# A stack of attention, feed-forward and convolution stages over eight batches

A Trainium2 kernel in raw Bass, and a series of changes to it. Each change is traced through the code, then its result is given.

The kernel runs a list of stages, `plan`, over NB = 8 batches held in SBUF, with one program per engine: PE does matmuls and transposes into eight PSUM banks, ACT and DVE evacuate them and do the elementwise work, Pool computes powers and staging copies, and sync issues the DMAs. Each stage loops over the batches on the engines that work in it. Order between engines comes mostly from named semaphores whose thresholds `Val.at` computes as credit, plus increments of all earlier stages, plus `i` times the stage's count in `COUNTS`, plus `k`. In a `win` stage the sync engine copies half of `XH`, shifted by one token, into `HS` for the `mlp` stage to read. The last stage's batches are stored to `out` as their `xh_ready` counts are reached.

## The inputs

The reference program's inputs, by name, type and shape:

~~~text
L0_attn_a_x: float32 [8, 256, 128]
L0_attn_a_W_dq: float32 [32, 128]
L0_attn_a_W_uq: float32 [128, 32]
L0_attn_a_W_dkv: float32 [32, 128]
L0_attn_a_W_uk: float32 [128, 32]
L0_attn_a_W_uv: float32 [128, 32]
L0_attn_a_W_o: float32 [128, 128]
L0_attn_b_Wq: float32 [128, 128]
L0_attn_b_bq: float32 [128]
L0_attn_b_Wk: float32 [128, 128]
L0_attn_b_bk: float32 [128]
L0_attn_b_Wv: float32 [128, 128]
L0_attn_b_bv: float32 [128]
L0_attn_b_Wf: float32 [16, 128]
L0_attn_b_bf: float32 [16]
L0_attn_b_Wo: float32 [128, 128]
L0_attn_b_bo: float32 [128]
L0_ffn_w_gate: float32 [352, 128]
L0_ffn_w_up: float32 [352, 128]
L0_ffn_w_down: float32 [128, 352]
L1_attn_a_lmlg: float32 [128]
L1_attn_a_theta: float32 [128]
L1_attn_a_last_conv_init: float32 [128]
L1_attn_b_w_qkv: float32 [128, 3072]
L1_attn_b_w_gate: float32 [128, 1024]
L1_attn_b_w_out: float32 [1024, 128]
L1_ffn_wqkv: float32 [2, 128, 1536]
L1_ffn_q_scale: float32 [2, 64]
L1_ffn_k_scale: float32 [2, 64]
L1_ffn_wo: float32 [2, 512, 128]
L1_ffn_ln_g: float32 [2, 128]
L1_ffn_ln_b: float32 [2, 128]
L1_ffn_w1: float32 [2, 128, 682]
L1_ffn_b1: float32 [2, 682]
L1_ffn_w2: float32 [2, 341, 128]
L1_ffn_b2: float32 [2, 128]
~~~

## The kernel

This version passes the check below. Parts that the changes do not touch are left out, as marked.

~~~python
from contextlib import ExitStack
import numpy as np
import concourse.bass as bass
from concourse import mybir
F32 = mybir.dt.float32
BF16 = mybir.dt.bfloat16
U32 = mybir.dt.uint32
ALU = mybir.AluOpType
ACT = mybir.ActivationFunctionType
AX = mybir.AxisListType
P = 128
NB = 8
NT = 2
T = NT * P
C = 128
EPS = 1e-5
TWO_PI_HI = 6.28125
TWO_PI_LO = 2 * np.pi - TWO_PI_HI
N_SETUP = 31 + 7 + 6
N_SETUP_THETA = 29
PI_DOWN = 3.1415925
NEG = -1e30
AH, AHD, KVL, QL = 16, 8, 32, 32
FI = 352
NCH = 3
FBL = 16
WBL = 3 * NCH * P // FBL
CQ = 3 * C + 16
FH, FHD = 8, 64
F_UNITS = 6
HID = 341
FCH = 114
FROWS = [FCH, FCH, HID - 2 * FCH]
LH, LHD = 16, 64
GROUPS = LH // 2
A_UNITS = 12
WBANKS = [(0, 1, 2), (3, 6, 7)]
F_LAYOUT = []
# ... lines 39 to 41 left out
G_LAYOUT = [("wqkvG", 3 * LH * LHD), ("wgG", LH * LHD), ("woG", 8 * C)]
def pack_views(tensor, layout):
    views, at = {}, 0
    for name, n in layout:
        views[name] = tensor[:, at:at + n]
        at += n
    return views
STAGES = 8
STAGED = ("attn_a", "forget", "win", "lin")
def attn_unit(u, groups):
    if u < groups:
        return 0, [u + groups * n for n in range(4)], P
    v = u - groups
    j, n = v % groups, v // groups
    return 1, [j + groups * (2 * n), j + groups * (2 * n + 1)], T
COUNTS = {
# ... lines 58 to 69 left out
    "forget": {
        "dve_chain": 21, "var_ready": 1, "rstd_ready": 1, "xh_ready": 1,
        "stage_ready": 1, "xT_psum": 1, "xT_ready": 1, "c_proj": NT, "c_act": NT, "c_y": 1,
        "yT_psum": 1, "yT_ready": 1, "down_ready": 1, "down_used": 1,
    },
    "conv": {"dve_chain": 14, "var_ready": 1, "rstd_ready": 1, "xh_ready": 1},
    "win": {
        "dve_chain": 3, "stage_ready": 1, "xT_psum": 1, "xT_ready": 1, "qkv_ready": NT, "sq_ready": NT,
        "ssq_ready": NT, "inv_ready": NT, "rope_ready": NT, "rope_sum": NT, "qk_ready": NT,
        "qkT_psum": NT, "qkT_ready": NT, "s_ready": F_UNITS, "max_ready": F_UNITS, "exp_ready": F_UNITS,
        "pt_ready": F_UNITS, "pt_copied": F_UNITS, "pv_done": F_UNITS, "y_ready": NT,
        "yT_psum": NT, "yT_ready": NT, "down_ready": 1, "down_used": 1, "shift_done": 32,
    },
    "mlp": {
        "dve_chain": 9, "hvar_ready": 1, "hrstd_ready": 1, "hn_ready": 1, "xT_psum": 1, "xT_ready": 1,
        "ag_ready": NCH, "gelu_ready": NCH, "f_ready": NCH, "down_ready": 1, "down_used": 1,
    },
    "lin": {
        "dve_chain": 5 + 2 * GROUPS, "var_ready": 1, "rstd_ready": 1, "xh_ready": 1,
        "stage_ready": 1, "xT_psum": 1, "xT_ready": 1, "p_ready": 16, "p_used": 16, "phi_done": 8,
        "lin_s": LH, "lin_st": LH, "lin_av": GROUPS, "lin_y": GROUPS,
        "yT_psum": 4, "yT_ready": 4, "down_ready": 1, "down_used": 1,
    },
}
COUNTS["mlp_last"] = dict(COUNTS["mlp"], dve_chain=15, var_ready=1, rstd_ready=1, xh_ready=1)
PSUM_READ = {"norm0": [], "attn_a": ["exp_ready", "pt_copied", "misc_used", "o_used"],
             "ffn4": ["xT_ready", "hqT_ready", "h_ready", "down_used"],
             "forget": ["xT_ready", "c_act", "yT_ready", "down_used"], "conv": [],
             "win": ["exp_ready", "pt_copied", "y_ready", "yT_ready", "down_used"],
             "mlp": ["xT_ready", "f_ready", "down_used"], "mlp_last": ["xT_ready", "f_ready", "down_used"],
             "lin": ["lin_st", "lin_y", "yT_ready", "down_used"]}
ANNOUNCES = {"mlp": "down_used", "win": "down_used"}
CREDITS = {"xT_ready": 1, "misc_used": 1, "exp_ready": 4, "pt_ready": 2, "pt_copied": 2,
           "pv_done": 2, "o_used": 1, "h_ready": 2, "down_used": 1, "hqT_psum": 1,
           "shift_done": 16, "f_ready": 3, "p_used": 4, "phi_done": 2, "lin_st": 2, "lin_av": 2, "lin_y": 2}
NAMES = sorted({n for c in COUNTS.values() for n in c})
class Val:
    def __init__(self, sems, plan, at_stage):
        self.sems, self.counts = sems, COUNTS[plan[at_stage]]
        self.base = {n: CREDITS.get(n, 0) + NB * sum(COUNTS[k].get(n, 0) for k in plan[:at_stage])
                     for n in NAMES}
    def at(self, name, i, k):
        return i * self.counts.get(name, 0) + self.base[name] + k
    def before(self, name):
        return self.base[name]
class Chain:
    def __init__(self, eng, val, name, i):
        self.eng, self.val, self.name, self.i, self.n = eng, val, name, i, 0
    def mark(self, ins):
        self.n += 1
        ins.then_inc(self.val.sems[self.name], 1)
        return self.n
    def wait(self, n):
        self.eng.wait_ge(self.val.sems[self.name], self.val.at(self.name, self.i, n))
    def link(self, ins):
        self.wait(self.mark(ins))
    def close(self):
        want = self.val.counts.get(self.name, 0)
        assert self.n == want, (self.name, self.n, want)
def build(nc, x, out, consts, w, plan):
    with ExitStack() as ctx:
        def sb(name, shape, dt=F32):
            return ctx.enter_context(nc.sbuf_tensor(name, shape, dt))
        sems = {n: ctx.enter_context(nc.semaphore(n)) for n in NAMES}
        def sem(name):
            return ctx.enter_context(nc.semaphore(name))
        x_loaded, w_loaded, g_loaded, out_stored = sem("x_loaded"), sem("w_loaded"), sem("g_loaded"), sem("out_stored")
        setup_pe, setup_dve, setup_act, setup_pool = (sem("setup_pe"), sem("setup_dve"), sem("setup_act"), sem("setup_pool"))
        bank = [ctx.enter_context(nc.psum_tensor(f"bank{n}", [P, 512], F32)) for n in range(8)]
        def carve(name, members):
            size = max(sum(int(np.prod(shape)) for _, shape in alt) for alt in members)
            whole = sb(name, [P, size])
            views = {}
            for alt in members:
                at = 0
                for part, shape in alt:
                    n = int(np.prod(shape))
                    dims = " ".join("abcd"[:len(shape)])
                    views[part] = whole[:, at:at + n].rearrange(f"p ({dims}) -> p {dims}",
                                                                **dict(zip("abcd", shape)))
                    at += n
            return views
# ... lines 152 to 163 left out
        tmp |= carve("arena_conv", [[(n, [NT, C]) for n in ("cre", "cim", "s_re", "s_im", "m1", "m2", "m3", "m4")],
                                    [("gate", [NT, LH * LHD])]])
        tmp |= carve("arena_forget", [[("cE", [NT, 2 * C]), ("cR", [NT, 2 * C]), ("cQ", [NT, C]), ("yC", [NT, C])],
                                      [("gl", [NCH, T]), ("ff", [NCH, T])]])
        tmp |= carve("arena_history", [[("cK", [NB, NT, C]), ("cV", [NB, NT, C]), ("prod", [NB, NT * C])],
                                       [("packG", [w["packG"].shape[1]])]])
        X = sb("X", [P, NB, NT, C])
        XH = sb("XH", [P, NB, NT, C])
        stats = sb("stats", [P, NT, 6])
        mv = sb("mv", [P, NT, 2])
        var = sb("var", [P, NT])
        rstd = sb("rstd", [P, NT])
        hvar = sb("hvar", [P, NT])
        hrstd = sb("hrstd", [P, NT])
        scratch = sb("scratch", [P, 1])
        mhalf = sb("mhalf", [P, 32])
        xst = sb("xst", [P, NT, C])
        xT = sb("xT", [P, T])
        ident = sb("ident", [P, P])
        identb = sb("identb", [P, P], BF16)
        masks = tmp["masks"]
        maskb = sb("maskb", [P, 2, 512], BF16)
        blk = sb("blk", [P, AH])
        wuqT = sb("wuqT", [QL, C]); wdq = sb("wdq", [QL, C]); wuk = sb("wuk", [C, KVL])
        wdkvT4 = sb("wdkvT4", [C, 4, KVL]); wdkv = sb("wdkv", [KVL, C])
        wuv = sb("wuv", [C, KVL]); woTa = sb("woTa", [C, C])
# ... lines 190 to 233 left out
        HS = sb("HS", [P, NB, NT, C // 2])
# ... lines 235 to 242 left out
        ST = tmp["ST"]; rG4 = sb("rG4", [P, GROUPS, 4])
# ... lines 244 to 256 left out
        weight_loads += [(ident, consts["ident"]), (masks, consts["masks_a"]), (blk, consts["blk"]),
                        (wuqT, w["wuqT"]), (wdq, w["wdq"]), (wuk, w["wuk"]), (wdkv, w["wdkv"]),
                        (wuv, w["wuv"]), (woTa, w["woTa"])]
        weight_loads += [(wdkvT4[:, j, :], w["wdkvT"]) for j in range(4)]
        layer = [sum(k == "win" for k in plan[:n + 1]) % 2 ^ 1 for n in range(len(plan))]
        vals = [Val(sems, plan, n) for n in range(len(plan))]
        def credit(eng, *names):
            for n in names:
                eng.sem_inc(sems[n], CREDITS[n])
        block = ctx.enter_context(nc.Block())
        @block.sync
        def _(sp):
            credit(sp, "shift_done")
            sp.dma_start(X[:], x).then_inc(x_loaded, 16)
            sp.wait_ge(setup_pool, 1)
            for dst, src in weight_loads:
                sp.dma_start(dst[:] if not isinstance(dst, bass.AP) else dst, src).then_inc(w_loaded, 16)
            for n, kind in enumerate(plan):
                if kind == "conv":
                    sp.wait_ge(sems["xh_ready"], vals[n - 2].at("xh_ready", NB - 1, 1))
                    sp.dma_start(packG[:], w["packG"]).then_inc(g_loaded, 16)
                if not kind.startswith("win"):
                    continue
                v = vals[n]
                with sp.Fori(0, NB) as i:
                    sp.wait_ge(sems["shift_done"], v.at("shift_done", i, 0))
                    sp.wait_ge(sems["down_used"], v.at("down_used", i, 1))
                    sp.dma_start(HS[1:P, i], XH[0:P - 1, i, :, C // 2:C]).then_inc(sems["shift_done"], 16)
                    sp.dma_start(HS[0:1, i, 1], XH[P - 1:P, i, 0, C // 2:C]).then_inc(sems["shift_done"], 16)
            v = vals[-1]
            with sp.Fori(0, NB) as i:
                sp.wait_ge(sems["xh_ready"], v.at("xh_ready", i, 1))
                sp.dma_start(out[:, bass.ds(i, 1)], X[:, bass.ds(i, 1)]).then_inc(out_stored, 16)
            sp.wait_ge(out_stored, 16 * NB)
        @block.gpsimd
        def _(pool):
            pool.memset(wraw[:], 0.0).then_inc(setup_pool, 1)
            pool.memset(mhalf[:], -0.5).then_inc(setup_pool, 1)
            pool.memset(vaug[:], 1.0).then_inc(setup_pool, 1)
            pool.memset(hq[:], 0.0).then_inc(setup_pool, 1)
            pool.memset(ones1[:], 1.0).then_inc(setup_pool, 1)
            pool.memset(decay[:], 1.0).then_inc(setup_pool, 1)
            pool.memset(s_im[:], 0.0).then_inc(setup_pool, 1)
            pool.memset(HS[:], 0.0).then_inc(setup_pool, 1)
            pool.memset(hT[:], 0.0).then_inc(setup_pool, 1)
            pool.memset(vG[:], 1.0).then_inc(setup_pool, 1)
            pool.wait_ge(setup_pool, 10)
            for n, kind in enumerate(plan):
                v = vals[n]
                def rstd_of_batch(i):
                    pool.wait_ge(sems["var_ready"], v.at("var_ready", i, 1))
                    pool.tensor_tensor(rstd[:], var[:], mhalf[:, 0:NT], ALU.pow).then_inc(sems["rstd_ready"], 1)
                def stage_copy(i):
                    ready = ANNOUNCES.get(plan[n - 1], "xh_ready")
                    pool.wait_ge(sems[ready], vals[n - 1].at(ready, i, 1))
                    pool.wait_ge(sems["xT_ready"], v.at("xT_ready", i, 0))
                    pool.tensor_copy(xst[:], XH[:, i]).then_inc(sems["stage_ready"], 1)
                def rope_pool(i):
                    for t in range(NT):
                        pool.wait_ge(sems["ssq_ready"], v.at("ssq_ready", i, t + 1))
                        pool.tensor_tensor(inv[:, t, :, 0], ssq[:, t, :, 0], mhalf[:, 0:16], ALU.pow).then_inc(sems["inv_ready"], 1)
                        pool.wait_ge(sems["rope_ready"], v.at("rope_ready", i, t + 1))
                        pool.tensor_tensor(t1[:, t], t1[:, t], t2[:, t], ALU.add).then_inc(sems["rope_sum"], 1)
                with pool.Fori(0, NB) as i:
                    if kind in STAGED:
                        stage_copy(i)
                    if kind == "win":
                        rope_pool(i)
                    if kind.startswith("mlp"):
                        pool.wait_ge(sems["hvar_ready"], v.at("hvar_ready", i, 1))
                        pool.tensor_tensor(hrstd[:], hvar[:], mhalf[:, 0:NT], ALU.pow).then_inc(sems["hrstd_ready"], 1)
                    if kind not in ("win", "mlp"):
                        rstd_of_batch(i)
        @block.vector
        def _(dve):
            def settle():
                dve.memset(scratch[:], 0.0)
            def normalise(v, i, ch):
                settle()
                marks = [ch.mark(dve.bn_stats(stats[:, t], X[:, i, t])) for t in range(NT)]
                ch.wait(marks[-1])
                settle()
                for t in range(NT):
                    m = ch.mark(dve.bn_aggr(mv[:, t], stats[:, t]))
                ch.wait(m)
                dve.tensor_scalar(var[:], mv[:, :, 1], EPS, None, ALU.add).then_inc(sems["var_ready"], 1)
                dve.wait_ge(sems["rstd_ready"], v.at("rstd_ready", i, 1))
                ch.mark(dve.tensor_scalar(XH[:, i, 0], X[:, i, 0], mv[:, 0, 0:1], rstd[:, 0:1], ALU.subtract, ALU.mult))
                dve.tensor_scalar(XH[:, i, 1], X[:, i, 1], mv[:, 1, 0:1], rstd[:, 1:2], ALU.subtract,
                                  ALU.mult).then_inc(sems["xh_ready"], 1)
            def attn_max(v, i, u, heads, keys, out_):
                dve.wait_ge(sems["s_ready"], v.at("s_ready", i, u + 1))
                dve.tensor_reduce(out_[:, u, 0:heads], bank[u % 4][:].rearrange("p (h k) -> p h k", k=keys),
                                  AX.X, ALU.max, negate=True).then_inc(sems["max_ready"], 1)
            def attn_copy(v, i, u):
                dve.wait_ge(sems["pt_ready"], v.at("pt_ready", i, u + 1))
                dve.wait_ge(sems["pv_done"], v.at("pv_done", i, u - 1))
                dve.tensor_copy(probT[:, u % 2], bank[4 + u % 2][:]).then_inc(sems["pt_copied"], 1)
# ... lines 355 to 373 left out
                def blocks(a):
                    return a.rearrange("p (n k) -> p n k", k=FBL)
# ... lines 376 to 393 left out
            def residual(v, i, ch, src):
                dve.wait_ge(sems["down_ready"], v.at("down_ready", i, 1))
                dve.tensor_tensor(X[:, i].rearrange("p t c -> p (t c)"), X[:, i].rearrange("p t c -> p (t c)"),
                                  src, ALU.add).then_inc(sems["down_used"], 1)
                dve.wait_ge(sems["down_used"], v.at("down_used", i, 1))
                normalise(v, i, ch)
            def ffn4_x(v, i, vin):
                ch = Chain(dve, v, "quant_chain", i)
                dve.wait_ge(sems["xh_ready"], vin.at("xh_ready", i, 1))
                dve.wait_ge(sems["xT_ready"], v.at("xT_ready", i, 0))
                quantise([xq[:].rearrange("p (n k) -> p n k", k=FBL)], XH[:, i].rearrange("p t c -> p (t c)"),
                         NT * C // FBL, ch.link).then_inc(sems["xq_ready"], 1)
                ch.close()
# ... lines 407 to 444 left out
            def conv_step(v, i, vin):
                dve.wait_ge(sems["xh_ready"], vin.at("xh_ready", i, 1))
                ch = Chain(dve, v, "dve_chain", i)
                ch.mark(dve.tensor_tensor(m1[:], cre[:], s_re[:], ALU.mult))
# ... lines 449 to 458 left out
            def rope_half(bk, kind_, l, t, lo):
# ... lines 460 to 465 left out
                return ins
            def win(v, i, l):
                ch = Chain(dve, v, "dve_chain", i)
                for t in range(NT):
                    bq, bk = bank[WBANKS[t][0]], bank[WBANKS[t][1]]
                    dve.wait_ge(sems["sq_ready"], v.at("sq_ready", i, t + 1))
                    ch.link(dve.tensor_reduce(ssq[:, t], sq[:, t].rearrange("p (h d) -> p h d", d=FHD), AX.X, ALU.add))
                    dve.tensor_scalar(ssq[:, t], ssq[:, t], 1e-24, None, ALU.max).then_inc(sems["ssq_ready"], 1)
                    for m, bk_ in enumerate((bq, bk)):
                        dve.tensor_tensor(t1[:, t, 512 * m:512 * m + 512].rearrange("p (h d) -> p h d", d=FHD),
                                          bk_[:].rearrange("p (h d) -> p h d", d=FHD),
                                          rope[:, l, t, 2 * m:2 * m + 1].broadcast_to([P, FH, FHD]), ALU.mult)
                    rope_half(bq, 1, l, t, 0)
                    rope_half(bk, 3, l, t, 512).then_inc(sems["rope_ready"], 1)
                for t in range(NT):
                    dve.wait_ge(sems["inv_ready"], v.at("inv_ready", i, t + 1))
                    dve.wait_ge(sems["rope_sum"], v.at("rope_sum", i, t + 1))
                    dve.tensor_tensor(qk[:, t].rearrange("p (h d) -> p h d", d=FHD), t1[:, t].rearrange("p (h d) -> p h d", d=FHD),
                                      inv[:, t].broadcast_to([P, 16, FHD]), ALU.mult).then_inc(sems["qk_ready"], 1)
                for s in range(F_UNITS + 2):
                    if s < F_UNITS:
                        _, heads, keys = attn_unit(s, 2)
                        attn_max(v, i, s, len(heads), keys, nmaxF)
                    if s >= 2:
                        attn_copy(v, i, s - 2)
                dve.wait_ge(sems["pv_done"], v.at("pv_done", i, F_UNITS))
                ch.link(dve.reciprocal(rdenF[:], denF[:]))
                for t in range(NT):
                    dve.tensor_tensor(yF[:, t].rearrange("p (h d) -> p h d", d=FHD), bank[6 + t][:].rearrange("p (h d) -> p h d", d=FHD),
                                      rdenF[:, t].broadcast_to([P, FH, FHD]), ALU.mult).then_inc(sems["y_ready"], 1)
                dve.wait_ge(sems["down_ready"], v.at("down_ready", i, 1))
                dve.tensor_tensor(XH[:, i].rearrange("p t c -> p (t c)"), XH[:, i].rearrange("p t c -> p (t c)"),
                                  bank[0][:, 0:T], ALU.add).then_inc(sems["down_used"], 1)
                ch.close()
            def mlp(v, i, l, vin, last):
                ch = Chain(dve, v, "dve_chain", i)
                dve.wait_ge(sems["shift_done"], vin.at("shift_done", i, 32))
                dve.wait_ge(sems["down_used"], vin.at("down_used", i, 1))
                settle()
                for t in range(NT):
                    ch.mark(dve.bn_stats(stats2[:, t, 0], XH[:, i, t, 0:64]))
                    ch.mark(dve.bn_stats(stats2[:, t, 1], HS[:, i, t]))
                ch.wait(ch.n)
                settle()
                for t in range(NT):
                    ch.mark(dve.bn_aggr(mv[:, t], stats2[:, t].rearrange("p a b -> p (a b)")))
                ch.wait(ch.n)
                dve.tensor_scalar(hvar[:], mv[:, :, 1], EPS, None, ALU.add).then_inc(sems["hvar_ready"], 1)
                dve.wait_ge(sems["hrstd_ready"], v.at("hrstd_ready", i, 1))
                dve.wait_ge(sems["xT_ready"], v.at("xT_ready", i, 0))
                for t in range(NT):
                    ch.mark(dve.tensor_scalar(hn[:, t, 0:64], XH[:, i, t, 0:64], mv[:, t, 0:1], hrstd[:, t:t + 1], ALU.subtract, ALU.mult))
                    ins = dve.tensor_scalar(hn[:, t, 64:128], HS[:, i, t], mv[:, t, 0:1], hrstd[:, t:t + 1], ALU.subtract, ALU.mult)
                    if t == 0:
                        ch.mark(ins)
                ins.then_inc(sems["hn_ready"], 1)
                for c in range(NCH):
                    n = FROWS[c]
                    dve.wait_ge(sems["gelu_ready"], v.at("gelu_ready", i, c + 1))
                    dve.scalar_tensor_tensor(ff[0:n, c], bank[c][0:n, 0:T], b1s[0:n, l, c:c + 1], gl[0:n, c], ALU.add,
                                             ALU.mult).then_inc(sems["f_ready"], 1)
                dve.wait_ge(sems["down_ready"], v.at("down_ready", i, 1))
                dve.tensor_tensor(XH[:, i].rearrange("p t c -> p (t c)"), XH[:, i].rearrange("p t c -> p (t c)"),
                                  bank[3][:, 0:T], ALU.add).then_inc(sems["down_used"], 1)
                if last:
                    dve.wait_ge(sems["down_used"], v.at("down_used", i, 1))
# ... lines 532 to 534 left out
            def lin(v, i):
                ch = Chain(dve, v, "dve_chain", i)
                for n in range(8):
                    dve.wait_ge(sems["p_used"], v.at("p_used", i, n + 1))
                    dst = (QT, KT)[n // 4][:, 2 * (n % 4):2 * (n % 4) + 2]
                    dve.scalar_tensor_tensor(dst, eG[:, n % 2].rearrange("p (h c) -> p h c", h=2), 1.0,
                                             rG[:, n % 2].rearrange("p (h c) -> p h c", h=2), ALU.min, ALU.add).then_inc(sems["phi_done"], 1)
                for s in range(LH + 4):
                    if s < LH:
                        dve.wait_ge(sems["lin_s"], v.at("lin_s", i, s + 1))
                        dve.wait_ge(sems["lin_av"], v.at("lin_av", i, s // 2 - 1))
                        dve.tensor_tensor(ST[:, s % 4], bank[4 + s % 2][:, 0:3 * P], maskG[:], ALU.mult).then_inc(sems["lin_st"], 1)
                    if s >= 4 and s % 2 == 0:
                        g = (s - 4) // 2
                        dve.wait_ge(sems["lin_av"], v.at("lin_av", i, g + 1))
                        if g == 0:
                            dve.wait_ge(sems["p_used"], v.at("p_used", i, 16))
                        o = bank[6 + g % 2][:, 0:260].rearrange("p (c d) -> p c d", d=LHD + 1)
                        ch.link(dve.tensor_scalar(rG4[:, g], o[:, :, LHD], 1e-6, None, ALU.add))
                        ch.link(dve.reciprocal(rG4[:, g], rG4[:, g]))
                        for c in range(4):
                            hh, t = 2 * g + c // 2, c % 2
                            cols = slice(LHD * hh, LHD * hh + LHD)
                            ins = dve.scalar_tensor_tensor(yG[:, t, cols], o[:, c, 0:LHD], rG4[:, g, c:c + 1], gate[:, t, cols],
                                                           ALU.mult, ALU.mult)
                        ins.then_inc(sems["lin_y"], 1)
                residual(v, i, ch, bank[4][:, 0:T])
                ch.close()
            dve.wait_ge(w_loaded, 16 * len(weight_loads))
            dve.tensor_copy(identb[:], ident[:]).then_inc(setup_dve, 1)
            dve.tensor_copy(maskb[:], masks[:]).then_inc(setup_dve, 1)
# ... lines 566 to 572 left out
            dve.wait_ge(setup_pe, 3)
            dve.tensor_scalar(qproj[:], bank[2][:], float(AHD) ** -0.5, None, ALU.mult).then_inc(setup_dve, 1)
            dve.wait_ge(setup_pe, 4)
            dve.tensor_copy(ve[:], bank[3][0:KVL, 0:C]).then_inc(setup_dve, 1)
            dve.wait_ge(setup_pe, 5)
            dve.tensor_copy(vproj[:], bank[4][:, 0:C]).then_inc(setup_dve, 1)
            dve.wait_ge(setup_pool, 10)
            def slink(ins):
                slink.n += 1
                ins.then_inc(setup_dve, 1)
                dve.wait_ge(setup_dve, slink.n)
# ... lines 584 to 612 left out
            credit(dve, "pt_copied", "o_used", "h_ready", "down_used", "f_ready", "phi_done", "lin_st", "lin_y")
            dve.wait_ge(x_loaded, 16)
            for n, kind in enumerate(plan):
                v = vals[n]
# ... lines 617 to 619 left out
                    def ffn4_batch(i, last):
                        ch = Chain(dve, v, "dve_chain", i)
                        ffn4_h(v, i, ch)
                        if not last:
                            ffn4_x(v, i + 1, vin)
                        residual(v, i, ch, bank[7][:, 0:T])
                        ch.close()
# ... lines 627 to 657 left out
        def _(act):
            credit(act, "xT_ready", "misc_used", "exp_ready")
            def take(v, i, k, dst, src):
                act.wait_ge(sems["misc_ready"], v.at("misc_ready", i, k))
                act.activation(dst, src, ACT.Copy).then_inc(sems["misc_used"], 1)
            def take_xT(v, i, src):
                act.wait_ge(sems["xT_psum"], v.at("xT_psum", i, 1))
                act.activation(xT[:], src[:, 0:T], ACT.Copy).then_inc(sems["xT_ready"], 1)
            def attn_a(v, i):
                take_xT(v, i, bank[6])
# ... lines 668 to 688 left out
            def forget_act(v, s):
                take_xT(v, s, bank[6])
                for t in range(NT):
                    act.wait_ge(sems["c_proj"], v.at("c_proj", s, t + 1))
                    if s:
                        act.wait_ge(sems["c_y"], v.at("c_y", s, 0))
                    act.activation(cE[:, t], bank[t][:, 0:2 * C], ACT.Exp)
                    act.activation(cR[:, t], bank[t][:, 0:2 * C], ACT.Relu)
                    act.activation(cV[:, s, t], bank[t][:, 2 * C:3 * C], ACT.Copy)
                    act.activation(cEf[:, t], bank[t][:, 3 * C:CQ], ACT.Exp, scale=-1.0).then_inc(sems["c_act"], 1)
                act.wait_ge(sems["yT_psum"], v.at("yT_psum", s, 1))
                act.activation(yT[:], bank[2][:, 0:T], ACT.Copy).then_inc(sems["yT_ready"], 1)
            def win(v, i):
                act.wait_ge(sems["xT_psum"], v.at("xT_psum", i, 1))
                act.activation(hT[0:64, :], bank[4][0:64, 0:T], ACT.Copy)
                act.activation(hT[64:128, 1:T], bank[4][64:128, 0:T - 1], ACT.Copy).then_inc(sems["xT_ready"], 1)
                for t in range(NT):
                    bq, bk, bv = (bank[n] for n in WBANKS[t])
                    act.wait_ge(sems["qkv_ready"], v.at("qkv_ready", i, t + 1))
                    act.activation(sq[:, t, 0:512], bq[:], ACT.Square)
                    act.activation(sq[:, t, 512:1024], bk[:], ACT.Square)
                    act.activation(vF[:, t], bv[:], ACT.Copy).then_inc(sems["sq_ready"], 1)
                for t in range(NT):
                    act.wait_ge(sems["qkT_psum"], v.at("qkT_psum", i, t + 1))
                    act.activation(qTF[:, :, t * P:(t + 1) * P], bank[4][:].rearrange("p (h c) -> p h c", c=P), ACT.Copy)
                    act.activation(kTF[:, :, t * P:(t + 1) * P], bank[5][:].rearrange("p (h c) -> p h c", c=P),
                                   ACT.Copy).then_inc(sems["qkT_ready"], 1)
                for u in range(F_UNITS):
                    t, heads, keys = attn_unit(u, 2)
                    act.wait_ge(sems["max_ready"], v.at("max_ready", i, u + 1))
                    act.wait_ge(sems["pt_ready"], v.at("pt_ready", i, u - 1))
                    for n, hh in enumerate(heads):
                        ins = act.activation(prob[:, u % 2, n * keys:(n + 1) * keys], bank[u % 4][:, n * keys:(n + 1) * keys],
                                             ACT.Exp, bias=nmaxF[:, u, n:n + 1], accum_out=denF[:, t, hh])
                    ins.then_inc(sems["exp_ready"], 1)
                for t in range(NT):
                    act.wait_ge(sems["yT_psum"], v.at("yT_psum", i, t + 1))
                    act.activation(yTF[:, t].rearrange("p c k -> p (c k)"), bank[4 + t][:], ACT.Copy).then_inc(sems["yT_ready"], 1)
            def mlp(v, i, l):
                take_xT(v, i, bank[4])
                for c in range(NCH):
                    n = FROWS[c]
                    act.wait_ge(sems["ag_ready"], v.at("ag_ready", i, c + 1))
                    act.activation(gl[0:n, c], bank[c][0:n, T:2 * T], ACT.Gelu, bias=b1s[0:n, l, 3 + c:4 + c]).then_inc(sems["gelu_ready"], 1)
            def lin(v, i):
                take_xT(v, i, bank[6])
                for n in range(16):
                    b = bank[n % 4]
                    act.wait_ge(sems["p_ready"], v.at("p_ready", i, n + 1))
                    if n < 8:
                        act.wait_ge(sems["phi_done"], v.at("phi_done", i, n - 1))
                        act.activation(eG[:, n % 2], b[:], ACT.Exp)
                        ins = act.activation(rG[:, n % 2], b[:], ACT.Relu)
                    elif n < 12:
                        t, m = (n - 8) // 2, n % 2
                        ins = act.activation(vG[:, t, 8 * m:8 * m + 8, 0:LHD], b[:].rearrange("p (h d) -> p h d", d=LHD), ACT.Copy)
                    else:
                        t, m = (n - 12) // 2, n % 2
                        ins = act.activation(gate[:, t, 512 * m:512 * m + 512], b[:], ACT.Sigmoid)
                    ins.then_inc(sems["p_used"], 1)
                for b in range(4):
                    act.wait_ge(sems["yT_psum"], v.at("yT_psum", i, b + 1))
                    act.activation(yTG[:, b // 2, 4 * (b % 2):4 * (b % 2) + 4], bank[b][:].rearrange("p (c k) -> p c k", k=P),
                                   ACT.Copy).then_inc(sems["yT_ready"], 1)
            credit(act, "p_used")
            act.wait_ge(setup_pool, 10)
            act.wait_ge(w_loaded, 16 * len(weight_loads))
            act.activation(lg[:], lg[:], ACT.Exp).then_inc(setup_act, 1)
            act.wait_ge(setup_act, 1)
            act.activation(gam[:], lg[:], ACT.Exp, scale=-1.0).then_inc(setup_act, 1)
            act.wait_ge(setup_dve, N_SETUP_THETA)
            act.activation(sn[:], rr[:], ACT.Sin).then_inc(setup_act, 1)
            act.activation(cs[:], aa[:], ACT.Sin).then_inc(setup_act, 1)
            for n, kind in enumerate(plan):
                v = vals[n]
                if kind == "attn_a":
                    with act.Fori(0, NB) as i:
                        attn_a(v, i)
                if kind == "ffn4":
                    with act.Fori(0, NB) as i:
                        ffn4(v, i)
                if kind == "forget":
                    for s in range(NB):
                        forget_act(v, s)
                if kind == "win":
                    with act.Fori(0, NB) as i:
                        win(v, i)
                if kind.startswith("mlp"):
                    with act.Fori(0, NB) as i:
                        mlp(v, i, layer[n])
                if kind == "lin":
                    with act.Fori(0, NB) as i:
                        lin(v, i)
        @block.tensor
        def _(pe):
            pe.wait_ge(w_loaded, 16 * len(weight_loads))
            pe.matmul(bank[0][:, 0:C], wuqT[:], wdq[:], start=True, stop=True).then_inc(setup_pe, 1)
            pe.wait_ge(setup_dve, 3)
# ... lines 787 to 806 left out
            def attention(v, i, units, groups, mask, scores, values):
                for s in range(units + 3):
# ... lines 809 to 824 left out
                    if s >= 3:
# ... lines 826 to 833 left out
                        ins.then_inc(sems["pv_done"], 1)
            def win(v, i, l):
                transpose_stage(v, i, bank[4])
                pe.wait_ge(sems["down_used"], v.at("down_used", i, 0))
                for t in range(NT):
                    for m in range(3):
                        ins = pe.matmul(bank[WBANKS[t][m]][:], hT[:, t * P:(t + 1) * P], f_at[f"wqkv{l}"][:, 512 * m:512 * m + 512],
                                        start=True, stop=True)
                    ins.then_inc(sems["qkv_ready"], 1)
                for t in range(NT):
                    pe.wait_ge(sems["qk_ready"], v.at("qk_ready", i, t + 1))
                    if t:
                        pe.wait_ge(sems["qkT_ready"], v.at("qkT_ready", i, t))
                    for c in range(8):
                        ins = pe.transpose(bank[4 + c // 4][:, (c % 4) * P:(c % 4 + 1) * P], qk[:, t, c * P:(c + 1) * P], ident[:])
                    ins.then_inc(sems["qkT_psum"], 1)
                pe.wait_ge(sems["qkT_ready"], v.at("qkT_ready", i, NT))
                def scores(h, t, keys):
                    rows_ = slice(64 * (h % 2), 64 * (h % 2) + 64)
                    return qTF[rows_, h // 2, t * P:(t + 1) * P], kTF[rows_, h // 2, 0:keys]
                def values(h, t, kt, u, n):
                    return bank[6 + t][:, h * FHD:(h + 1) * FHD], vF[:, kt, h * FHD:(h + 1) * FHD], u in (0, 2) and n == 0
                attention(v, i, F_UNITS, 2, maskFb, scores, values)
                for t in range(NT):
                    pe.wait_ge(sems["y_ready"], v.at("y_ready", i, t + 1))
                    for c in range(4):
                        ins = pe.transpose(bank[4 + t][:, c * P:(c + 1) * P], yF[:, t, c * P:(c + 1) * P], ident[:])
                    ins.then_inc(sems["yT_psum"], 1)
                for t in range(NT):
                    pe.wait_ge(sems["yT_ready"], v.at("yT_ready", i, t + 1))
                    for c in range(4):
                        ins = pe.matmul(bank[0][:, t * P:(t + 1) * P], yTF[:, t, c], f_at[f"wo{l}"][:, c * C:(c + 1) * C],
                                        start=(c == 0), stop=(c == 3))
                ins.then_inc(sems["down_ready"], 1)
            def mlp(v, i, l):
                pe.wait_ge(sems["hn_ready"], v.at("hn_ready", i, 1))
                pe.transpose(bank[4][:, 0:P], hn[:, 0], ident[:])
                pe.transpose(bank[4][:, P:T], hn[:, 1], ident[:]).then_inc(sems["xT_psum"], 1)
                pe.wait_ge(sems["xT_ready"], v.at("xT_ready", i, 1))
                for c in range(NCH):
                    n = FROWS[c]
                    pe.wait_ge(sems["f_ready"], v.at("f_ready", i, c - 2))
                    for m in range(2):
                        lo = HID * m + FCH * c
                        ins = pe.matmul(bank[c][0:n, m * T:(m + 1) * T], w1s[:, l, lo:lo + n], xT[:], start=True, stop=True)
                    ins.then_inc(sems["ag_ready"], 1)
                pe.wait_ge(sems["down_used"], v.at("down_used", i, 0))
                pe.wait_ge(sems["f_ready"], v.at("f_ready", i, NCH))
                for t in range(NT):
                    pe.matmul(bank[3][:, t * P:(t + 1) * P], ones1[:], f_at[f"b2_{l}"][0:1, :], start=True, stop=False)
# ... lines 884 to 888 left out
            def lin(v, i):
                transpose_stage(v, i, bank[6])
                wg, wq_ = g_at["wgG"], g_at["wqkvG"]
                for n in range(16):
                    pe.wait_ge(sems["p_used"], v.at("p_used", i, n - 3))
                    if n < 8:
                        for m in range(2):
# ... lines 896 to 901 left out
                    ins.then_inc(sems["p_ready"], 1)
                pe.wait_ge(sems["phi_done"], v.at("phi_done", i, 8))
                pe.wait_ge(sems["p_used"], v.at("p_used", i, 12))
                pe.wait_ge(sems["down_used"], v.at("down_used", i, 0))
                for s in range(LH + 2):
                    if s < LH:
                        rows_ = slice(64 * (s % 2), 64 * (s % 2) + 64)
                        q, k = QT[rows_, s // 2], KT[rows_, s // 2]
                        b = bank[4 + s % 2]
                        pe.wait_ge(sems["lin_st"], v.at("lin_st", i, s - 1))
                        pe.matmul(b[:, 0:T], k[:, 0:P], q, start=True, stop=True)
                        pe.matmul(b[:, T:T + P], k[:, P:T], q[:, P:T], start=True, stop=True).then_inc(sems["lin_s"], 1)
                    if s >= 3 and s % 2 == 1:
                        g = (s - 3) // 2
                        pe.wait_ge(sems["lin_st"], v.at("lin_st", i, 2 * g + 2))
                        pe.wait_ge(sems["lin_y"], v.at("lin_y", i, g - 1))
                        for m in range(2):
                            h = 2 * g + m
# ... lines 920 to 924 left out
                            ins = pe.matmul(o[:, c + 65:c + 130], a[:, T:T + P], vG[:, 1, h], start=False, stop=True, skip_group_check=True)
                        ins.then_inc(sems["lin_av"], 1)
                pe.wait_ge(sems["lin_y"], v.at("lin_y", i, GROUPS))
                for b in range(4):
                    for c in range(4):
# ... lines 930 to 938 left out
            def ffn4(v, i):
                pe.wait_ge(sems["xq_ready"], v.at("xq_ready", i, 1))
                pe.transpose(bank[4][:, 0:P], xq[:, 0:P], ident[:])
                pe.transpose(bank[4][:, P:T], xq[:, P:T], ident[:]).then_inc(sems["xT_psum"], 1)
                pe.wait_ge(sems["xT_ready"], v.at("xT_ready", i, 1))
                for t in range(NT):
                    pe.wait_ge(sems["h_ready"], v.at("h_ready", i, t - 1))
# ... lines 946 to 977 left out
            def taken(v, i, k):
                pe.wait_ge(sems["misc_used"], v.at("misc_used", i, k))
            def transpose_stage(v, i, dst):
                pe.wait_ge(sems["stage_ready"], v.at("stage_ready", i, 1))
                pe.transpose(dst[:, 0:P], xst[:, 0], ident[:])
                pe.transpose(dst[:, P:T], xst[:, 1], ident[:]).then_inc(sems["xT_psum"], 1)
                pe.wait_ge(sems["xT_ready"], v.at("xT_ready", i, 1))
            def attn_a(v, i):
                taken(v, i, 0)
# ... lines 987 to 999 left out
                def scores(h, t, keys):
                    rows_ = slice(32 * (h % 4), 32 * (h % 4) + 32)
                    return qT[rows_, h // 4, t * P:(t + 1) * P], ckvT[rows_, 0:keys]
                def values(h, t, kt, u, n):
                    o = (t * AH + h) * 9
                    return bank[7][:, o:o + 9], vaug[:, kt, h], u == 0 and n == 0
                attention(v, i, A_UNITS, 4, maskb, scores, values)
            for n, kind in enumerate(plan):
# ... lines 1008 to 1025 left out
                if kind == "lin":
                    pe.wait_ge(g_loaded, 16)
                    with pe.Fori(0, NB) as i:
                        lin(v, i)
def tile_tokens(a):
    return np.ascontiguousarray(a.reshape(NB, NT, P, C).transpose(2, 0, 1, 3))
# ... lines 1032 to 1040 left out
def chunk_rows(a, rows):
    n = -(-a.shape[0] // rows)
    out = np.zeros((n * rows, a.shape[1]), a.dtype)
    out[:a.shape[0]] = a
    return out.reshape(n, rows, -1).transpose(1, 0, 2).reshape(rows, -1)
def swap_halves(a):
    return np.concatenate([a[FHD // 2:], a[:FHD // 2]])
def constants():
# ... lines 1049 to 1051 left out
    m[:, 0] = np.tile(causal, (1, 4))
    m[:, 1] = np.tile(np.concatenate([np.zeros((P, P)), causal], 1), (1, 2))
# ... lines 1054 to 1057 left out
    mf = np.stack([np.tile(band0, (1, 4)), np.tile(band1, (1, 2))], 1)
# ... lines 1059 to 1073 left out
def kernel(**inputs):
# ... lines 1075 to 1103 left out
    def give(name, array):
        array = np.ascontiguousarray(array)
        arrays["in_" + name] = array
        return nc.dram_tensor("in_" + name, array.shape, mybir.dt.from_np(array.dtype), kind="ExternalInput").ap()
# ... lines 1108 to 1110 left out
    out = nc.dram_tensor("out_0_dram", (P, NB, NT, C), F32, kind="ExternalOutput").ap()
# ... lines 1112 to 1116 left out
~~~

## The check

Each version is built for the chip and then run in the instruction-level simulator with its race detector on. The run must end, and the outputs must be finite and agree with the reference within bounds. A version can fail by a data race (a PSUM bank conflict among them), a semaphore race, a deadlock, NaN or inf, wrong values, a read of memory that it has not written, or a refusal by the build. The simulator fills memory that was never written with NaN and refuses most reads of bytes that still belong to an earlier tile.

## Change 1, to the kernel above

~~~diff
--- before.py
+++ after.py
@@ -751,7 +751,7 @@
                     act.activation(yTG[:, b // 2, 4 * (b % 2):4 * (b % 2) + 4], bank[b][:].rearrange("p (c k) -> p c k", k=P),
                                    ACT.Copy).then_inc(sems["yT_ready"], 1)
             credit(act, "p_used")
-            act.wait_ge(setup_pool, 10)
+            act.wait_ge(setup_pool, 11)
             act.wait_ge(w_loaded, 16 * len(weight_loads))
             act.activation(lg[:], lg[:], ACT.Exp).then_inc(setup_act, 1)
             act.wait_ge(setup_act, 1)
@@ -771,6 +771,7 @@
                     for s in range(NB):
                         forget_act(v, s)
                 if kind == "win":
+                    act.wait_ge(setup_pool, 12)
                     with act.Fori(0, NB) as i:
                         win(v, i)
                 if kind.startswith("mlp"):
~~~

The scalar engine's setup wait on `setup_pool` is raised from 10 to 11, and a wait for 12 is added before its `win` loop. Two things are to be checked: whether `setup_pool` receives enough increments for both thresholds to be reached, and whether whatever produces those increments can run without first needing work from the scalar engine.

The gpsimd block opens with ten memsets, from `wraw` to `vG`, each with `.then_inc(setup_pool, 1)`, and then waits for 10. Its stage loops raise `rstd_ready`, `stage_ready`, `inv_ready`, `rope_sum` and `hrstd_ready`, not `setup_pool`. The semaphore stops at 10, one short of the first new threshold and two short of the second.

The ten memsets stand ahead of every wait on Pool, so they need nothing from ACT and all run. ACT gives its credits and then parks at `act.wait_ge(setup_pool, 11)`, ahead of `act.activation(lg[:], lg[:], ACT.Exp)`. From there `setup_act` stays at 0 and no stage on ACT starts, so no `take_xT` raises `xT_ready` above its credit of 1.

PE's `transpose_stage` waits for `xT_ready` at `at(i, 1)`, which is 2 or more, and Pool's `stage_copy` for batch 1 needs that same increment. Progress by either would not add to `setup_pool` anyway. The wait for 12 before the `win` loop is a second fault, behind the first on the same engine and never reached. ACT is parked for good.

Verdict: it deadlocks.

Result: the version deadlocked.

~~~text
DeadlockException: Deadlock detected!
simulate(): machine quiescent with 15 timeline(s) still parked — deadlock:
  The program has branches, so an instruction said to be still to come may never run.
  Core 0: ACT is stuck at I-2859 (EventSemaphore, just before kernel.py:756): setup_pool (Sem162) is 10 and must be >= 11. Everything found on this core that adds to it has run; PL I-307 (Memset, kernel.py:302) is the las
~~~

## Change 2, to the kernel above

~~~diff
--- before.py
+++ after.py
@@ -283,6 +283,7 @@
                     sp.wait_ge(sems["down_used"], v.at("down_used", i, 1))
                     sp.dma_start(HS[1:P, i], XH[0:P - 1, i, :, C // 2:C]).then_inc(sems["shift_done"], 16)
                     sp.dma_start(HS[0:1, i, 1], XH[P - 1:P, i, 0, C // 2:C]).then_inc(sems["shift_done"], 16)
+                    sp.wait_ge(sems["shift_done"], v.at("shift_done", i, 32))
             v = vals[-1]
             with sp.Fori(0, NB) as i:
                 sp.wait_ge(sems["xh_ready"], v.at("xh_ready", i, 1))
~~~

A wait on `shift_done` is added at the end of each iteration of the sync engine's `win` loop, after the two copies into `HS`. Two things are to be checked: whether the threshold `v.at("shift_done", i, 32)` is reached by the credit and the copies issued so far, and whether no engine needs a later sync instruction before those copies can complete.

The sync block credits `shift_done` with 16, which is the base of the first `win` stage. Each iteration issues two copies that add 16 each, matching the 32 in `COUNTS["win"]`. When the copies of iterations 0 to `i` have landed, the count is base + 32(i + 1). The new threshold is base + 32i + 32, the same number: 48 for batch 0 and 272 for batch 7 of the first stage. Credit and issued copies reach it exactly.

The two copies are dispatched before the wait, behind the `down_used` wait that releases `XH[:, i]`, and need no further sync instruction to finish. The leading wait of the next iteration is `v.at("shift_done", i + 1, 0)`, also base + 32i + 32, so between iterations sync is held by the same count as by the leading wait.

After batch 7 the wait is met by copies already in flight. DVE's `win` waits on products of ACT, Pool and PE, and `mlp` takes its `shift_done` count from these same copies. Nothing that the copies need lies behind the new wait.

Verdict: it passes the check.

Result: the version passed the check.

## Change 3, on top of change 2

~~~diff
--- before.py
+++ after.py
@@ -81,7 +81,7 @@
         "yT_psum": NT, "yT_ready": NT, "down_ready": 1, "down_used": 1, "shift_done": 32,
     },
     "mlp": {
-        "dve_chain": 9, "hvar_ready": 1, "hrstd_ready": 1, "hn_ready": 1, "xT_psum": 1, "xT_ready": 1,
+        "dve_chain": 9, "var_ready": 1, "rstd_ready": 1, "hn_ready": 1, "xT_psum": 1, "xT_ready": 1,
         "ag_ready": NCH, "gelu_ready": NCH, "f_ready": NCH, "down_ready": 1, "down_used": 1,
     },
     "lin": {
@@ -91,7 +91,7 @@
         "yT_psum": 4, "yT_ready": 4, "down_ready": 1, "down_used": 1,
     },
 }
-COUNTS["mlp_last"] = dict(COUNTS["mlp"], dve_chain=15, var_ready=1, rstd_ready=1, xh_ready=1)
+COUNTS["mlp_last"] = dict(COUNTS["mlp"], dve_chain=15, xh_ready=1)
 PSUM_READ = {"norm0": [], "attn_a": ["exp_ready", "pt_copied", "misc_used", "o_used"],
              "ffn4": ["xT_ready", "hqT_ready", "h_ready", "down_used"],
              "forget": ["xT_ready", "c_act", "yT_ready", "down_used"], "conv": [],
@@ -101,7 +101,7 @@
 ANNOUNCES = {"mlp": "down_used", "win": "down_used"}
 CREDITS = {"xT_ready": 1, "misc_used": 1, "exp_ready": 4, "pt_ready": 2, "pt_copied": 2,
            "pv_done": 2, "o_used": 1, "h_ready": 2, "down_used": 1, "hqT_psum": 1,
-           "shift_done": 16, "f_ready": 3, "p_used": 4, "phi_done": 2, "lin_st": 2, "lin_av": 2, "lin_y": 2}
+           "f_ready": 3, "p_used": 4, "phi_done": 2, "lin_st": 2, "lin_av": 2, "lin_y": 2}
 NAMES = sorted({n for c in COUNTS.values() for n in c})
 class Val:
     def __init__(self, sems, plan, at_stage):
@@ -173,8 +173,6 @@
         mv = sb("mv", [P, NT, 2])
         var = sb("var", [P, NT])
         rstd = sb("rstd", [P, NT])
-        hvar = sb("hvar", [P, NT])
-        hrstd = sb("hrstd", [P, NT])
         scratch = sb("scratch", [P, 1])
         mhalf = sb("mhalf", [P, 32])
         xst = sb("xst", [P, NT, C])
@@ -266,7 +264,6 @@
         block = ctx.enter_context(nc.Block())
         @block.sync
         def _(sp):
-            credit(sp, "shift_done")
             sp.dma_start(X[:], x).then_inc(x_loaded, 16)
             sp.wait_ge(setup_pool, 1)
             for dst, src in weight_loads:
@@ -279,7 +276,6 @@
                     continue
                 v = vals[n]
                 with sp.Fori(0, NB) as i:
-                    sp.wait_ge(sems["shift_done"], v.at("shift_done", i, 0))
                     sp.wait_ge(sems["down_used"], v.at("down_used", i, 1))
                     sp.dma_start(HS[1:P, i], XH[0:P - 1, i, :, C // 2:C]).then_inc(sems["shift_done"], 16)
                     sp.dma_start(HS[0:1, i, 1], XH[P - 1:P, i, 0, C // 2:C]).then_inc(sems["shift_done"], 16)
@@ -323,10 +319,7 @@
                         stage_copy(i)
                     if kind == "win":
                         rope_pool(i)
-                    if kind.startswith("mlp"):
-                        pool.wait_ge(sems["hvar_ready"], v.at("hvar_ready", i, 1))
-                        pool.tensor_tensor(hrstd[:], hvar[:], mhalf[:, 0:NT], ALU.pow).then_inc(sems["hrstd_ready"], 1)
-                    if kind not in ("win", "mlp"):
+                    else:
                         rstd_of_batch(i)
         @block.vector
         def _(dve):
@@ -511,12 +504,12 @@
                 for t in range(NT):
                     ch.mark(dve.bn_aggr(mv[:, t], stats2[:, t].rearrange("p a b -> p (a b)")))
                 ch.wait(ch.n)
-                dve.tensor_scalar(hvar[:], mv[:, :, 1], EPS, None, ALU.add).then_inc(sems["hvar_ready"], 1)
-                dve.wait_ge(sems["hrstd_ready"], v.at("hrstd_ready", i, 1))
+                dve.tensor_scalar(var[:], mv[:, :, 1], EPS, None, ALU.add).then_inc(sems["var_ready"], 1)
+                dve.wait_ge(sems["rstd_ready"], v.at("rstd_ready", i, 1))
                 dve.wait_ge(sems["xT_ready"], v.at("xT_ready", i, 0))
                 for t in range(NT):
-                    ch.mark(dve.tensor_scalar(hn[:, t, 0:64], XH[:, i, t, 0:64], mv[:, t, 0:1], hrstd[:, t:t + 1], ALU.subtract, ALU.mult))
-                    ins = dve.tensor_scalar(hn[:, t, 64:128], HS[:, i, t], mv[:, t, 0:1], hrstd[:, t:t + 1], ALU.subtract, ALU.mult)
+                    ch.mark(dve.tensor_scalar(hn[:, t, 0:64], XH[:, i, t, 0:64], mv[:, t, 0:1], rstd[:, t:t + 1], ALU.subtract, ALU.mult))
+                    ins = dve.tensor_scalar(hn[:, t, 64:128], HS[:, i, t], mv[:, t, 0:1], rstd[:, t:t + 1], ALU.subtract, ALU.mult)
                     if t == 0:
                         ch.mark(ins)
                 ins.then_inc(sems["hn_ready"], 1)
~~~

`mlp` now uses `var` and `rstd` with their semaphores instead of `hvar` and `hrstd`; the `shift_done` credit and leading wait go, while the trailing wait stays. Two things are to be checked: whether the `shift_done` thresholds match the copies issued without the credit, and whether `rstd_of_batch` runs once for each `var` that `mlp` and `normalise` produce in an `mlp_last` iteration.

With the credit gone from both `CREDITS` and the sync block, the first `win` stage has base 0 for `shift_done`. Two copies of 16 per iteration bring the count to 32(i + 1), and the trailing wait asks for 32i + 32, so a batch has landed before the next pair is issued. `mlp` waits for the same number. This place holds.

`COUNTS["mlp_last"]` inherits one `var_ready` and one `rstd_ready`, and Pool's `else` branch runs `rstd_of_batch(i)` once per iteration. DVE writes `var` twice there. Let B be the base. In iteration 0 `mlp` raises `var_ready` to B + 1, Pool answers with `rstd_ready` at B + 1, and `hn` is computed.

Then `normalise` raises `var_ready` to B + 2 and waits for `rstd_ready` at B + 1, which is already there. DVE goes on to read `rstd[:, 0:1]` for `XH[:, i, 0]`. Pool's iteration 1 waits for `var_ready` at B + 2, which that same `normalise` has just supplied, so its pow writes `rstd` while DVE reads it. No wait orders the two.

Verdict: it fails with a data race.

Result: the version failed with a data race.

~~~text
RaceCondition: Single-core race (core 0)
WRITE(rstd) without proper synchronization with prior op READ(rstd) which is DVE instruction #2006, but this WRITE is only synchronized with DVE instructions through #2005.
Prior Instruction I-2143 : DVE TensorScalarPtr wait:S[rstd_ready]>=R[DVE_tmp_2092] out=[dt.float32@XH_set:R[DVE_tmp_2057][[2048, 128], [1, 128]]] in=[dt.float32@X_set:R[DVE_tmp_2122][[2048, 128], [1, 128]], dt.float32@mv_set:[[4, 128], [1, 1]], dt.float32@rstd_set:[[2, 128], [1, 1]]] op0=AluOpType.subtract reverse0=False op1=AluOpType.mult reverse1=False apply_transpose=False is_tensor_scalar_addr=False is_scalar_tensor_tensor=False is_tensor_tensor_scan=False negate_second_output=False  update:S[dve_chain]++1
[cut]
~~~
